# Merging the two row-normalisation statistic chains of the last dense stage into one per step, with a new order of work on the Pool and Vector engines

A Trainium2 kernel in raw Bass, reviewed for correctness before it was run.

## The reference

~~~python
import numpy as np
import jax
import jax.numpy as jnp
def _softmax(x, axis=-1):
    return jax.nn.softmax(x, axis=axis)
def _gelu(x):
    return jax.nn.gelu(x, approximate=True)
def _silu(x):
    return jax.nn.silu(x)
def _sigmoid(x):
    return jax.nn.sigmoid(x)
def _layernorm(x, axis=-1, eps=1e-05):
    m = jnp.mean(x, axis=axis, keepdims=True)
    v = jnp.var(x, axis=axis, keepdims=True)
    return (x - m) / jnp.sqrt(v + eps)
def _scatter_add(tgt, idx, src, axis=0):
    return tgt.at[idx].add(src)
def _segment_sum(src, seg, n):
    return jax.ops.segment_sum(src, seg, n)
kernel_name = 'mk_gnn_resnorm_d2_gnn_r64_f189a7'
def setup_inputs(seed: int=0):
    np.random.seed(seed)
    _w = jnp.asarray
    def _rec_inputs():
        import jax
        import jax.numpy as jnp
        _gk = jax.random.key(seed)
        x = -0.0003713 + 1 * jax.random.normal(jax.random.fold_in(_gk, 1), (50000, 256), jnp.float32)
        src = jax.random.randint(jax.random.fold_in(_gk, 2), (12500,), 0, 50000, jnp.int32)
        dst = jax.random.randint(jax.random.fold_in(_gk, 3), (12500,), 0, 50000, jnp.int32)
        _o = jnp.argsort(dst, stable=True)
        src = src[_o]
        dst = dst[_o]
        edge_attr_256 = 0.000133148 + 1.00009 * jax.random.normal(jax.random.fold_in(_gk, 12), (12500, 256), jnp.float32)
        edge_attr_256_n2 = 0.000133148 + 1.00009 * jax.random.normal(jax.random.fold_in(_gk, 13), (12500, 256), jnp.float32)
        edge_type_2 = jax.random.randint(jax.random.fold_in(_gk, 15), (12500,), 0, 2, jnp.int32)
        return (x, src, dst, edge_attr_256, edge_attr_256_n2, edge_type_2)
    x, src, dst, edge_attr_256, edge_attr_256_n2, edge_type_2 = _rec_inputs()
    def _L0_gnn_setup():
        import jax, jax.numpy as jnp
        import numpy as np
        N, E, H = (50000, 6250, 256)
        EPS = 1e-05
        def _bn(h, g, b):
            mean = h.mean(0)
            var = h.var(0)
            return (h - mean) * jax.lax.rsqrt(var + EPS) * g + b
        key = jax.random.key(seed)
        ks = jax.random.split(key, 12)
        s = 1.0 / np.sqrt(H)
        return {'x': jax.random.normal(ks[0], (N, H), jnp.float32), 'edge_index': jax.random.randint(ks[1], (2, E), 0, N, jnp.int32), 'edge_attr': jax.random.normal(ks[2], (E, H), jnp.float32), 'bases': jax.random.normal(ks[3], (E, H), jnp.float32), 'W_pre': jax.random.normal(ks[4], (H, H), jnp.float32) * s, 'b_pre': jnp.zeros((H,), jnp.float32), 'W1': jax.random.normal(ks[5], (H, H), jnp.float32) * s, 'b1': jnp.zeros((H,), jnp.float32), 'g1': jnp.ones((H,), jnp.float32), 'be1': jnp.zeros((H,), jnp.float32), 'W2': jax.random.normal(ks[6], (H, H), jnp.float32) * s, 'b2': jnp.zeros((H,), jnp.float32), 'g2': jnp.ones((H,), jnp.float32), 'be2': jnp.zeros((H,), jnp.float32)}
    _L0_gnn_all = _L0_gnn_setup()
    _L0_gnn_in = {k: v for k, v in _L0_gnn_all.items() if k in ('W_pre', 'b_pre', 'W1', 'b1', 'g1', 'be1', 'W2', 'b2', 'g2', 'be2')}
    del _L0_gnn_all
    def _L1_gnn_setup():
        import jax, jax.numpy as jnp
        import numpy as np
        N_NODES = 10000
        N_EDGES = 5000
        D = 256
        D_OUT = 256
        NUM_REL = 2
        key = jax.random.key(seed)
        ks = jax.random.split(key, 16)
        s = 1.0 / np.sqrt(D)
        inp = {}
        inp['feat'] = jax.random.normal(ks[0], (N_NODES, D), dtype=jnp.float32)
        inp['src'] = jax.random.randint(ks[1], (N_EDGES,), 0, N_NODES, dtype=jnp.int32)
        inp['dst'] = jax.random.randint(ks[2], (N_EDGES,), 0, N_NODES, dtype=jnp.int32)
        inp['rel'] = jax.random.randint(ks[3], (N_EDGES,), 0, NUM_REL, dtype=jnp.int32)
        inp['W_rel'] = jax.random.normal(ks[4], (NUM_REL, D, D), dtype=jnp.float32) * s
        inp['b_rel'] = jax.random.normal(ks[5], (NUM_REL, D), dtype=jnp.float32) * s
        inp['W_ih'] = jax.random.normal(ks[6], (4 * D, D), dtype=jnp.float32) * s
        inp['b_ih'] = jax.random.normal(ks[7], (4 * D,), dtype=jnp.float32) * s
        inp['b_hh'] = jax.random.normal(ks[8], (4 * D,), dtype=jnp.float32) * s
        h = D // 2
        inp['W1'] = jax.random.normal(ks[9], (h, D), dtype=jnp.float32) * s
        inp['b1'] = jax.random.normal(ks[10], (h,), dtype=jnp.float32) * s
        inp['W2'] = jax.random.normal(ks[11], (h, h), dtype=jnp.float32) * (1.0 / np.sqrt(h))
        inp['b2'] = jax.random.normal(ks[12], (h,), dtype=jnp.float32) * (1.0 / np.sqrt(h))
        inp['W3'] = jax.random.normal(ks[13], (D_OUT, h), dtype=jnp.float32) * (1.0 / np.sqrt(h))
        inp['b3'] = jax.random.normal(ks[14], (D_OUT,), dtype=jnp.float32) * (1.0 / np.sqrt(h))
        return inp
    _L1_gnn_all = _L1_gnn_setup()
    _L1_gnn_in = {k: v for k, v in _L1_gnn_all.items() if k in ('W_rel', 'b_rel', 'W_ih', 'b_ih', 'b_hh', 'W1', 'b1', 'W2', 'b2', 'W3', 'b3')}
    del _L1_gnn_all
    return {'x': x, 'src': src, 'dst': dst, 'edge_attr_256': edge_attr_256, 'edge_attr_256_n2': edge_attr_256_n2, 'edge_type_2': edge_type_2, 'L0_gnn_W_pre': _L0_gnn_in['W_pre'], 'L0_gnn_b_pre': _L0_gnn_in['b_pre'], 'L0_gnn_W1': _L0_gnn_in['W1'], 'L0_gnn_b1': _L0_gnn_in['b1'], 'L0_gnn_g1': _L0_gnn_in['g1'], 'L0_gnn_be1': _L0_gnn_in['be1'], 'L0_gnn_W2': _L0_gnn_in['W2'], 'L0_gnn_b2': _L0_gnn_in['b2'], 'L0_gnn_g2': _L0_gnn_in['g2'], 'L0_gnn_be2': _L0_gnn_in['be2'], 'L1_gnn_W_rel': _L1_gnn_in['W_rel'], 'L1_gnn_b_rel': _L1_gnn_in['b_rel'], 'L1_gnn_W_ih': _L1_gnn_in['W_ih'], 'L1_gnn_b_ih': _L1_gnn_in['b_ih'], 'L1_gnn_b_hh': _L1_gnn_in['b_hh'], 'L1_gnn_W1': _L1_gnn_in['W1'], 'L1_gnn_b1': _L1_gnn_in['b1'], 'L1_gnn_W2': _L1_gnn_in['W2'], 'L1_gnn_b2': _L1_gnn_in['b2'], 'L1_gnn_W3': _L1_gnn_in['W3'], 'L1_gnn_b3': _L1_gnn_in['b3']}
def reference(x, src, dst, edge_attr_256, edge_attr_256_n2, edge_type_2, L0_gnn_W_pre, L0_gnn_b_pre, L0_gnn_W1, L0_gnn_b1, L0_gnn_g1, L0_gnn_be1, L0_gnn_W2, L0_gnn_b2, L0_gnn_g2, L0_gnn_be2, L1_gnn_W_rel, L1_gnn_b_rel, L1_gnn_W_ih, L1_gnn_b_ih, L1_gnn_b_hh, L1_gnn_W1, L1_gnn_b1, L1_gnn_W2, L1_gnn_b2, L1_gnn_W3, L1_gnn_b3):
    import jax
    import jax.numpy as jnp
    def _L0_gnn_ref(x, edge_index, edge_attr, bases, W_pre, b_pre, W1, b1, g1, be1, W2, b2, g2, be2):
        import jax, jax.numpy as jnp
        import numpy as np
        N, E, H = (50000, 6250, 256)
        EPS = 1e-05
        def _bn(h, g, b):
            mean = h.mean(0)
            var = h.var(0)
            return (h - mean) * jax.lax.rsqrt(var + EPS) * g + b
        src_idx, dst_idx = (edge_index[0], edge_index[1])
        edge_feat = jax.nn.gelu((x[src_idx] + edge_attr) @ W_pre + b_pre, approximate=False) * bases
        aggr = jax.ops.segment_sum(edge_feat, dst_idx, num_segments=N)
        y = x + aggr
        h = jnp.maximum(_bn(y @ W1 + b1, g1, be1), 0.0)
        h = jnp.maximum(_bn(h @ W2 + b2, g2, be2), 0.0)
        return y + h
    def _L1_gnn_ref(feat, src, dst, rel, W_rel, b_rel, W_ih, b_ih, b_hh, W1, b1, W2, b2, W3, b3):
        import jax, jax.numpy as jnp
        import numpy as np
        N_NODES = 10000
        N_EDGES = 5000
        D = 256
        D_OUT = 256
        NUM_REL = 2
        n_nodes = feat.shape[0]
        S = feat[src]
        def edge_nn(x, W, b):
            h = jax.nn.relu(x @ W.T + b)
            return jax.nn.relu(h @ W.T + b)
        msgs = jnp.zeros_like(S)
        for r in range(W_rel.shape[0]):
            msgs = jnp.where((rel == r)[:, None], edge_nn(S, W_rel[r], b_rel[r]), msgs)
        agg = jax.ops.segment_sum(msgs, dst, num_segments=n_nodes)
        gates = agg @ W_ih.T + b_ih + b_hh
        i, f, g, o = jnp.split(gates, 4, axis=-1)
        c = jax.nn.sigmoid(i) * jnp.tanh(g)
        hn = jax.nn.sigmoid(o) * jnp.tanh(c)
        x = jax.nn.relu(hn @ W1.T + b1)
        x = jax.nn.relu(x @ W2.T + b2)
        return x @ W3.T + b3
    edge_index = jnp.stack([src, dst])
    x = _layernorm(x + _L0_gnn_ref(x, edge_index, edge_attr_256, edge_attr_256_n2, L0_gnn_W_pre, L0_gnn_b_pre, L0_gnn_W1, L0_gnn_b1, L0_gnn_g1, L0_gnn_be1, L0_gnn_W2, L0_gnn_b2, L0_gnn_g2, L0_gnn_be2), axis=-1)
    x = _layernorm(x + _L1_gnn_ref(x, src, dst, edge_type_2, L1_gnn_W_rel, L1_gnn_b_rel, L1_gnn_W_ih, L1_gnn_b_ih, L1_gnn_b_hh, L1_gnn_W1, L1_gnn_b1, L1_gnn_W2, L1_gnn_b2, L1_gnn_W3, L1_gnn_b3), axis=-1)
    return x
_drawn_inputs = setup_inputs
def setup_inputs(seed=0):
    import zlib
    import numpy as np
    out = dict(_drawn_inputs(seed))
    spreads = {'L0_gnn_b_pre': (0.0, 0.423),
     'L0_gnn_b1': (0.0, 0.8),
     'L0_gnn_g1': (1.0, 0.2),
     'L0_gnn_be1': (0.0, 0.317),
     'L0_gnn_b2': (0.0, 0.8),
     'L0_gnn_g2': (1.0, 0.2),
     'L0_gnn_be2': (0.0, 0.1)}
    factors = {'L1_gnn_W_rel': 3.206,
     'L1_gnn_b_rel': 8.0,
     'L1_gnn_W_ih': 2.732,
     'L1_gnn_b_ih': 8.0,
     'L1_gnn_b_hh': 8.0,
     'L1_gnn_W1': 2.715}
    for name, (base, spread) in spreads.items():
        noise = np.random.default_rng([zlib.crc32(name.encode()), seed]).standard_normal(out[name].shape)
        drawn = base * np.exp(spread * noise) if base else spread * noise
        out[name] = jnp.asarray(drawn.astype(out[name].dtype))
    for name, factor in factors.items():
        out[name] = (out[name] * factor).astype(out[name].dtype)
    return out
~~~

## The kernel before

This version passed the check below.

Parts that the change does not touch are left out, as marked.

~~~python
from contextlib import ExitStack, contextmanager
import numpy as np
import concourse.bass as bass
from concourse import mybir
F32 = mybir.dt.float32
F32R = mybir.dt.float32r
I32 = mybir.dt.int32
ALU = mybir.AluOpType
ACT = mybir.ActivationFunctionType
P = 128
F = 256
C = F // P
J = 4
B = J * P
EPS = 1e-5
NO_NODE = -5.0
REL, IH, M1, M2, M3, NBLK = 0, 8, 20, 22, 23, 25
GATES = 3
GATE_ROWS = (0, 2, 3)
class Shapes:
    def __init__(self, nodes, edges):
        self.N, self.E = nodes, edges
# ... lines 23 to 49 left out
def setup(nc, A, K, S):
    with ExitStack() as c:
        used = c.enter_context(stage_semaphores(nc))
        def sb(name, shape, dt=F32):
            return c.enter_context(nc.sbuf_tensor(name, shape, dt))
        def sem(name):
            used.append(nc.alloc_semaphore(name))
# ... lines 57 to 80 left out
        wt = c.enter_context(nc.psum_tensor("wt", [P, 28, P], F32))
        small = c.enter_context(nc.psum_tensor("small", [P, 512], F32))
# ... lines 83 to 240 left out
def edges0(nc, A, K, S):
    with ExitStack() as c:
        used = c.enter_context(stage_semaphores(nc))
        def sb(name, shape, dt=F32):
            return c.enter_context(nc.sbuf_tensor(name, shape, dt))
        def sem(name):
            used.append(nc.alloc_semaphore(name))
# ... lines 248 to 260 left out
        pT = [c.enter_context(nc.psum_tensor(f"pT{n}", [P, C, B], F32)) for n in range(2)]
        pU = c.enter_context(nc.psum_tensor("pU", [P, J, F], F32))
        pS = [c.enter_context(nc.psum_tensor(f"pS{n}", [P, 512], F32)) for n in range(2)]
# ... lines 264 to 273 left out
        LAST = S.EB - 1
# ... lines 275 to 344 left out
        def _(pe):
# ... lines 346 to 352 left out
            def dense(k, b):
                pe.wait_ge(lo_done, k + 1)
                wait(pe, gelu_done, k)
                for j in range(J):
                    pe.matmul(pU[:, j], K.ones[0:1, :], K.rows_h[0:1, 0, :], start=True, stop=False)
                    pe.matmul(pU[:, j], K.ones[0:1, :], K.rows_l[0:1, 0, :], start=False, stop=False)
                    for cc in range(C):
                        cols = slice(j * P, (j + 1) * P)
                        last = mm3(pe, pU[:, j], (e_h[:, b, cc, cols], e_l[:, b, cc, cols]),
                                   (K.w0_h[:, 0, cc], K.w0_l[:, 0, cc]), False, cc == C - 1)
                last.then_inc(u_done, 1)
            def segments(k, b, first=False):
                for j in range(tiles(k)):
                    t = J * k + j
# ... lines 367 to 381 left out
            for cc in range(C):
                for j in range(J):
                    last = pe.transpose(pT[0][:, cc, j * P:(j + 1) * P], e_in[:, 0, j, cc * P:(cc + 1) * P], K.ident[:])
            last.then_inc(turned, 1)
            pe.wait_ge(first_sum, 1)
            dense(0, 0)
# ... lines 388 to 398 left out
        def _(act):
            def hi(k, b):
                act.wait_ge(turned, k + 1)
                act.wait_ge(u_done, k)
                act.activation(e_h[:, b], pT[b][:], ACT.Copy).then_inc(hi_done, 1)
            def gelus(k, b):
                act.wait_ge(u_done, k + 1)
                act.wait_ge(msg_done, k)
                act.activation(gelu[:, b], pU[:], ACT.Gelu).then_inc(gelu_done, 1)
            def out(k, b, first=False):
                for j in range(tiles(k)):
                    act.wait_ge(tile_sum, J * k + j + 1)
                    if j == 0 and not first:
                        act.wait_ge(stored[b], (k - b) * 8)
                    act.activation(sums[:, b, j], pS[j % 2][:, 0:F], ACT.Copy).then_inc(tile_out, 1)
            act.wait_ge(turned, 1)
            act.activation(e_h[:, 0], pT[0][:], ACT.Copy).then_inc(hi_done, 1)
            for k, b in ((0, 0), (1, 1)):
                if k:
                    gelus(k, b)
                else:
                    act.wait_ge(u_done, 1)
                    act.activation(gelu[:, 0], pU[:], ACT.Gelu).then_inc(gelu_done, 1)
                hi(k + 1, 1 - b)
# ... lines 423 to 431 left out
        def _(dve):
            def add(k, b):
                dve.wait_ge(in_full[b], in_sum(k, b))
                dve.wait_ge(got_full[b], 16 * J * ((k - b) // 2 + 1) if isinstance(k, int) else (k - b) * 32 + 64)
                dve.tensor_tensor(out=e_in[:, b], in0=got[:, b], in1=attr[:, b], op=ALU.add).then_inc(added, 1)
            def in_sum(k, b):
                if isinstance(k, int):
                    return 48 * ((k - b) // 2 + 1)
                return (k - b) * 24 + 48
            def message(k, b):
                dve.wait_ge(gelu_done, k + 1)
                dve.tensor_tensor(out=msg[:, b], in0=gelu[:, b], in1=bases[:, b], op=ALU.mult).then_inc(msg_done, 1)
            def lo(k, b):
                dve.wait_ge(hi_done, k + 1)
                dve.tensor_tensor(out=e_l[:, b], in0=pT[b][:], in1=e_h[:, b].bitcast(F32), op=ALU.subtract).then_inc(lo_done, 1)
            def mask(k, b, first=False):
                if not first:
                    dve.wait_ge(tile_out, J * k - J)
# ... lines 450 to 470 left out
def scatter0(nc, A, K, S):
    with ExitStack() as c:
        used = c.enter_context(stage_semaphores(nc))
        def sem(name):
            used.append(nc.alloc_semaphore(name))
            return used[-1]
        rows = c.enter_context(nc.sbuf_tensor("sc_rows", [P, 2, 2, F], F32))
        idx = c.enter_context(nc.sbuf_tensor("sc_idx", [P, 2, 2], I32))
# ... lines 479 to 500 left out
        def _(pool):
            pool.wait_ge(K.copied, 32)
            def scatter(s, b, first=False):
                if not first:
                    pool.wait_ge(done[b], 16 * (s - b))
# ... lines 506 to 511 left out
                for j in range(2):
                    pool.indirect_dma_start(
                        out=A["y"], out_offset=bass.IndirectOffsetOnAxis(ap=idx[:, b, j:j + 1], axis=0),
                        in_=rows[:, b, j], in_offset=None, compute_op=ALU.add).then_inc(done[b], 16)
            scatter(0, 0, True)
            scatter(1, 1, True)
# ... lines 518 to 545 left out
def bn_coefficients(nc, sem, sb, K, which, stats, name):
# ... lines 547 to 551 left out
    def on_vector(dve):
# ... lines 553 to 555 left out
        dve.wait_ge(step, 1)
        dve.tensor_scalar(out=var[:], in0=mv[:, :, 1], scalar1=EPS, scalar2=None, op0=ALU.add).then_inc(var_ready, 1)
        dve.tensor_tensor(out=tmp[:, 0], in0=mv[:, :, 0], in1=b, op=ALU.add).then_inc(step, 1)
        dve.wait_ge(step, 2)
        dve.tensor_tensor(out=tmp[:, 1], in0=b, in1=tmp[:, 0], op=ALU.subtract)
        dve.wait_ge(rstd_ready, 1)
        dve.tensor_tensor(out=coef[:, 0], in0=g, in1=rstd[:], op=ALU.mult).then_inc(step, 1)
        dve.wait_ge(step, 3)
        dve.tensor_tensor(out=tmp[:, 0], in0=tmp[:, 1], in1=coef[:, 0], op=ALU.mult).then_inc(step, 1)
        dve.wait_ge(step, 4)
        dve.tensor_tensor(out=coef[:, 1], in0=tmp[:, 0], in1=be, op=ALU.add).then_inc(ready, 1)
    def on_pool(pool):
        pool.wait_ge(var_ready, 1)
        pool.tensor_tensor(out=rstd[:], in0=var[:], in1=K.minus_half[:, 0:C], op=ALU.pow).then_inc(rstd_ready, 1)
    return coef, ready, on_vector, on_pool
def dense1(nc, A, K, S):
    with ExitStack() as c:
        used = c.enter_context(stage_semaphores(nc))
        def sb(name, shape, dt=F32):
            return c.enter_context(nc.sbuf_tensor(name, shape, dt))
        def sem(name):
            used.append(nc.alloc_semaphore(name))
# ... lines 578 to 581 left out
        pT = [c.enter_context(nc.psum_tensor(f"d1_pT{n}", [P, C, B], F32)) for n in range(2)]
        pH = [c.enter_context(nc.psum_tensor(f"d1_pH{n}", [P, C, B], F32)) for n in range(2)]
# ... lines 584 to 591 left out
        def _(sp):
# ... lines 593 to 595 left out
            def step(k, q):
                y_next, h_now = (k + 5, k - 1) if isinstance(k, int) else (sp.snap(k + 5), sp.snap(k - 1))
                if real(k + 5) and real(k + 1):
                    sp.wait_ge(turned, k + 2)
                    sp.dma_start(y[:, (q + 1) % 4], rows(y_next)).then_inc(full[(q + 1) % 4], 16)
                if real(k - 1):
# ... lines 602 to 608 left out
        def _(pe):
            pe.sem_inc(product, 1)
            def turn(k, q):
# ... lines 612 to 614 left out
                for cc in range(C):
                    for j in range(J):
                        at = j * F + cc * P
                        last = pe.transpose(pT[b][:, cc, j * P:(j + 1) * P], y[:, q, at:at + P], K.ident[:])
                last.then_inc(turned, 1)
            def multiply(k, q):
                b = q % 2
# ... lines 622 to 639 left out
        def _(act):
            act.sem_inc(h_done, 2)
            def hi(k, b):
                act.wait_ge(turned, k + 1)
                wait(act, product, k)
                act.activation(y_h[:, b], pT[b][:], ACT.Copy).then_inc(hi_done, 1)
# ... lines 646 to 663 left out
        def _(dve):
            def lo(k, b):
                dve.wait_ge(hi_done, k + 1)
                dve.tensor_tensor(out=y_l[:, b], in0=pT[b][:], in1=y_h[:, b].bitcast(F32), op=ALU.subtract).then_inc(lo_done, 1)
            def stats(k, b, tail=False):
                dve.wait_ge(product, k + 2)
# ... lines 670 to 687 left out
def dense2(nc, A, K, S):
    with ExitStack() as c:
        used = c.enter_context(stage_semaphores(nc))
        def sb(name, shape, dt=F32):
            return c.enter_context(nc.sbuf_tensor(name, shape, dt))
        def sem(name):
            used.append(nc.alloc_semaphore(name))
# ... lines 695 to 702 left out
        pH = [c.enter_context(nc.psum_tensor(f"d2_pH{n}", [P, C, B], F32)) for n in range(2)]
# ... lines 704 to 713 left out
        def _(sp):
# ... lines 715 to 723 left out
            def step(k, q):
                h1_next, sums_next, h_now = ((k + 6, k + 4, k - 1) if isinstance(k, int) else
                                             (sp.snap(k + 6), sp.snap(k + 4), sp.snap(k - 1)))
                if real(k + 6) and real(k + 2):
                    sp.wait_ge(relu_done, k + 3)
                    load_h1(h1_next, (q + 2) % 4)
                if real(k + 4) and real(k):
# ... lines 731 to 755 left out
        def _(act):
            act.sem_inc(h_done, 2)
            act.wait_ge(coef_ready, 1)
            def relu(k, q):
                act.wait_ge(full[q], 4 * (k - q) + 16)
                wait(act, lo_done, k - 1)
                for cc in range(C):
                    last = act.activation(r[:, q % 2, cc], h1[:, q, cc * B:(cc + 1) * B], ACT.Relu,
                                          bias=coef[:, 1, cc:cc + 1], scale=coef[:, 0, cc:cc + 1])
                last.then_inc(relu_done, 1)
            def out(k, q):
                act.wait_ge(stats_done, k + 1)
# ... lines 768 to 783 left out
        def _(pool):
            coef_pool(pool)
            def subtract_half(k, q):
# ... lines 787 to 791 left out
                pool.tensor_copy(idx[:, q:q + 1], K.target[:, bass.ds(k, 1)])
                pool.tensor_scalar(out=half[:, q], in0=sums[:, q], scalar1=-0.5, scalar2=None, op0=ALU.mult).then_inc(halved, 1)
                pool.wait_ge(halved, k + 1)
                pool.sem_inc(pool_past, 1)
                pool.indirect_dma_start(
                    out=A["y"], out_offset=bass.IndirectOffsetOnAxis(ap=idx[:, q:q + 1], axis=0),
                    in_=half[:, q], in_offset=None, compute_op=ALU.add).then_inc(added[q], 16)
            for k, q in quarters(0):
                subtract_half(k, q)
# ... lines 801 to 808 left out
        def _(dve):
            coef_vector(dve)
            def parts(k, b):
                dve.wait_ge(relu_done, k + 1)
                wait(dve, product, k)
                dve.sem_inc(dve_past, 1)
                dve.tensor_copy(r_h[:, b], r[:, b]).then_inc(hi_done, 1)
                dve.wait_ge(hi_done, k + 1)
                dve.tensor_tensor(out=r_l[:, b], in0=r[:, b], in1=r_h[:, b].bitcast(F32), op=ALU.subtract).then_inc(lo_done, 1)
            def stats(k, b, tail=False):
                dve.wait_ge(product, k + 2)
# ... lines 820 to 835 left out
            stats(S.NB - 2, 0)
            stats(S.NB - 1, 1, True)
def row_stats(dve, stats, rows, done):
    for j in range(J):
        last = dve.bn_stats(stats[:, j], rows[:, j])
    last.then_inc(done, 1)
def row_moments(dve, mv, stats, past, done):
    dve.sem_inc(past, 1)
    for j in range(J):
        last = dve.bn_aggr(mv[:, j], stats[:, j])
    last.then_inc(done, 1)
def dense3(nc, A, K, S):
    with ExitStack() as c:
        used = c.enter_context(stage_semaphores(nc))
        def sb(name, shape, dt=F32):
            return c.enter_context(nc.sbuf_tensor(name, shape, dt))
        def sem(name):
            used.append(nc.alloc_semaphore(name))
            return used[-1]
        h2 = sb("d3_h2", [P, 4, C * B])
        y = sb("d3_y", [P, 4, J * F])
        r = sb("d3_r", [P, 2, C, B])
        s = sb("d3_s", [P, 2, J, F])
        x1 = sb("d3_x1", [P, 4, J, F])
        u = sb("d3_u", [P, 4, J, F])
        o = sb("d3_o", [P, 4, J, F])
        st1, st2 = sb("d3_st1", [P, 4, J, 6]), sb("d3_st2", [P, 4, J, 6])
        mv1, mv2 = sb("d3_mv1", [P, 4, J, 2]), sb("d3_mv2", [P, 4, J, 2])
        v1, v2 = sb("d3_v1", [P, 4, J]), sb("d3_v2", [P, 4, J])
        rs1, rs2 = sb("d3_rs1", [P, 4, J]), sb("d3_rs2", [P, 4, J])
        nm, nb = sb("d3_nm", [P, 4, J]), sb("d3_nb", [P, 4, J])
        pN = [c.enter_context(nc.psum_tensor(f"d3_pN{n}", [P, J, F], F32)) for n in range(2)]
        h2_full, y_full = [sem(f"d3_h2_full{n}") for n in range(4)], [sem(f"d3_y_full{n}") for n in range(4)]
        x1_out, o_out = ([sem(f"d3_x1_out{n}") for n in range(4)],
                               [sem(f"d3_o_out{n}") for n in range(4)])
        relu_done, turned, s_done, st1_done, mv1_done, v1_done, rs1_done, x1_done = (
            sem("d3_relu"), sem("d3_turned"), sem("d3_s_done"), sem("d3_st1_done"), sem("d3_mv1_done"),
            sem("d3_v1_done"), sem("d3_rs1_done"), sem("d3_x1_done"))
        dve_past = sem("d3_dve_past")
        u_done, st2_done, mv2_done, v2_done, rs2_done, nb_done, o_done, past = (
            sem("d3_u_done"), sem("d3_st2_done"), sem("d3_mv2_done"), sem("d3_v2_done"), sem("d3_rs2_done"),
            sem("d3_nb_done"), sem("d3_o_done"), sem("d3_past"))
        coef, coef_ready, coef_vector, coef_pool = bn_coefficients(nc, sem, sb, K, 1, K.stats2, "bn2")
        block = c.enter_context(nc.Block())
        real = batch_of(S)
        @block.sync
        def _(sp):
            rows = node_rows(A["y"], S)
            x1_rows, out_rows = node_rows(A["x1"], S), node_rows(A["out"], S)
            def load_h2(k, q):
                sp.dma_start(h2[:, q], A["h2"][bass.ds(k, 1)].rearrange("o p f -> (o p) f")).then_inc(h2_full[q], 16)
            def load_y(k, q):
                sp.dma_start(y[:, q], rows(k)).then_inc(y_full[q], 16)
            def at(k):
                return k if isinstance(k, int) else sp.snap(k)
            def fresh(k):
                return slice(S.dup, P) if isinstance(k, int) and k == S.NB - 1 else slice(0, P)
            for q in range(4):
                load_h2(q, q)
                load_y(q, q)
            def step(k, q):
                h2_next, y_next, x1_now, o_now = at(k + 7), at(k + 6), at(k + 1), at(k - 1)
                if real(k + 7) and real(k + 3):
                    sp.wait_ge(relu_done, k + 4)
                    load_h2(h2_next, (q + 3) % 4)
                if real(k + 6) and real(k + 2):
                    sp.wait_ge(s_done, k + 3)
                    load_y(y_next, (q + 2) % 4)
                if real(k + 1):
                    sp.wait_ge(x1_done, k + 2)
                    b, some = (q + 1) % 4, fresh(k + 1)
                    sp.dma_start(x1_rows(x1_now)[some], x1[some, b].rearrange("p j f -> p (j f)")).then_inc(x1_out[b], 16)
                if real(k - 1):
                    sp.wait_ge(o_done, k)
                    b, some = (q - 1) % 4, fresh(k - 1)
                    sp.dma_start(out_rows(o_now)[some], o[some, b].rearrange("p j f -> p (j f)")).then_inc(o_out[b], 16)
# ... lines 912 to 916 left out
        def _(pe):
            def turn(k, b):
                pe.wait_ge(relu_done, k + 1)
                wait(pe, s_done, k - 1)
                for j in range(J):
                    for cc in range(C):
                        last = pe.transpose(pN[b][:, j, cc * P:(cc + 1) * P], r[:, b, cc, j * P:(j + 1) * P], K.ident[:])
                last.then_inc(turned, 1)
            turn(0, 0)
            turn(1, 1)
            with pe.Fori(0, (S.NB - 2) // 2) as i:
                for k, b in halves(i):
                    turn(k + 2, b)
        @block.scalar
        def _(act):
            act.wait_ge(coef_ready, 1)
            def relu(k, q):
                act.wait_ge(h2_full[q], 4 * (k - q) + 16)
                wait(act, turned, k - 1)
                for cc in range(C):
                    last = act.activation(r[:, q % 2, cc], h2[:, q, cc * B:(cc + 1) * B], ACT.Relu,
                                          bias=coef[:, 1, cc:cc + 1], scale=coef[:, 0, cc:cc + 1])
                last.then_inc(relu_done, 1)
            def normed(k, q):
                act.wait_ge(nb_done, k + 1)
                wait(act, o_out[q], 4 * (k - q))
                for j in range(J):
                    last = act.activation(o[:, q, j], u[:, q, j], ACT.Identity, bias=nb[:, q, j:j + 1],
                                          scale=rs2[:, q, j:j + 1])
                last.then_inc(o_done, 1)
            def step(k, q):
                if real(k + 3):
                    relu(k + 3, (q + 3) % 4)
                if real(k - 1):
                    normed(k - 1, (q - 1) % 4)
            batch_steps(act, S, step, 4)
        @block.gpsimd
        def _(pool):
            coef_pool(pool)
            def rstd(k, b, mv, mv_done, v, v_done, rs, rs_done):
                pool.wait_ge(mv_done, k + 1)
                pool.sem_inc(past, 1)
                pool.tensor_scalar(out=v[:, b], in0=mv[:, b, :, 1], scalar1=EPS, scalar2=None, op0=ALU.add).then_inc(v_done, 1)
                pool.wait_ge(v_done, k + 1)
                pool.tensor_tensor(out=rs[:, b], in0=v[:, b], in1=K.minus_half[:, 0:J], op=ALU.pow).then_inc(rs_done, 1)
            def first(k, q):
                rstd(k, q, mv1, mv1_done, v1, v1_done, rs1, rs1_done)
            def second(k, q):
                b = q
                pool.wait_ge(mv2_done, k + 1)
                pool.sem_inc(past, 1)
                pool.tensor_scalar(out=nm[:, b], in0=mv2[:, b, :, 0], scalar1=-1.0, scalar2=None, op0=ALU.mult)
                rstd(k, b, mv2, mv2_done, v2, v2_done, rs2, rs2_done)
                pool.wait_ge(rs2_done, k + 1)
                pool.tensor_tensor(out=nb[:, b], in0=nm[:, b], in1=rs2[:, b], op=ALU.mult).then_inc(nb_done, 1)
            def add_base(k, q):
                pool.wait_ge(x1_done, k + 1)
                wait(pool, o_done, k - 3)
                wide = K.base[:].rearrange("p (o f) -> p o f", o=1).to_broadcast([P, J, F])
                pool.tensor_tensor(out=u[:, q], in0=x1[:, q], in1=wide, op=ALU.add).then_inc(u_done, 1)
            def step(k, q):
                if real(k - 1):
                    second(k - 1, (q - 1) % 4)
                if real(k + 2):
                    first(k + 2, (q + 2) % 4)
                if real(k + 1):
                    add_base(k + 1, (q + 1) % 4)
            batch_steps(pool, S, step, 4)
        @block.vector
        def _(dve):
            coef_vector(dve)
            def add(k, q):
                b = q % 2
                dve.wait_ge(turned, k + 1)
                dve.wait_ge(y_full[q], 4 * (k - q) + 16)
                wait(dve, x1_done, k - 1)
                dve.scalar_tensor_tensor(out=s[:, b], in0=y[:, q].rearrange("p (j f) -> p j f", j=J), scalar=2.0,
                                         in1=pN[b][:], op0=ALU.mult, op1=ALU.add).then_inc(s_done, 1)
                dve.wait_ge(s_done, k + 1)
                row_stats(dve, st1[:, q], s[:, b], st1_done)
                dve.wait_ge(st1_done, k + 1)
                row_moments(dve, mv1[:, q], st1[:, q], dve_past, mv1_done)
            def normed(k, q):
                dve.wait_ge(rs1_done, k + 1)
                wait(dve, x1_out[q], 4 * (k - q))
                for j in range(J):
                    last = dve.tensor_scalar(out=x1[:, q, j], in0=s[:, q % 2, j], scalar1=mv1[:, q, j, 0:1],
                                             scalar2=rs1[:, q, j:j + 1], op0=ALU.subtract, op1=ALU.mult)
                last.then_inc(x1_done, 1)
            def second(k, q):
                dve.wait_ge(u_done, k + 1)
                row_stats(dve, st2[:, q], u[:, q], st2_done)
                dve.wait_ge(st2_done, k + 1)
                row_moments(dve, mv2[:, q], st2[:, q], dve_past, mv2_done)
            def step(k, q):
                if real(k + 2):
                    add(k + 2, (q + 2) % 4)
                if real(k + 1):
                    normed(k + 1, (q + 1) % 4)
                if real(k):
                    second(k, q)
            batch_steps(dve, S, step, 4)
def edges1(nc, A, K, S):
    with ExitStack() as c:
        used = c.enter_context(stage_semaphores(nc))
        def sb(name, shape, dt=F32):
            return c.enter_context(nc.sbuf_tensor(name, shape, dt))
        def sem(name):
            used.append(nc.alloc_semaphore("e1_" + name))
            return used[-1]
        def part(name, shape):
            return sb(name + "_h", shape, F32R), sb(name + "_l", shape, F32R)
        xs, xd = sb("e1_xs", [P, 2, J, F]), sb("e1_xd", [P, 2, J, F])
        idx = sb("e1_idx", [P, 3, 2, J], I32)
        dst_row, rel_row = sb("e1_dst_row", [P, 2, B], I32), sb("e1_rel_row", [P, 2, B], I32)
        has_rel = sb("e1_has_rel", [P, 2, 2, B])
        has_k = sb("e1_has_k", [2, 2, B], F32R)
        same, cont = sb("e1_same", [P, 2, J, P]), sb("e1_cont", [P, 2, J, P])
        xt = part("e1_xt", [P, C, B])
        hid = [sb(f"e1_hid{r}", [P, C, B]) for r in range(2)]
        hidp = [part(f"e1_hidp{r}", [P, C, B]) for r in range(2)]
        msg = sb("e1_msg", [P, J, F])
        agg = sb("e1_agg", [P, C, B])
        aggp = part("e1_aggp", [P, C, B])
        gate = [sb(f"e1_gate{g}", [P, C, B]) for g in range(GATES)]
        cell, cell_t, hn = sb("e1_cell", [P, C, B]), sb("e1_cell_t", [P, C, B]), sb("e1_hn", [P, C, B])
        hnp = part("e1_hnp", [P, C, B])
        m1, m2 = sb("e1_m1", [P, B]), sb("e1_m2", [P, B])
# ... lines 1045 to 1049 left out
        pX = c.enter_context(nc.psum_tensor("pX", [P, C, B], F32))
        pR = c.enter_context(nc.psum_tensor("pR", [P, C, B], F32))
        pG = c.enter_context(nc.psum_tensor("pG", [P, C, B], F32))
        pM = c.enter_context(nc.psum_tensor("pM", [P, J, F], F32))
# ... lines 1054 to 1069 left out
        EB = S.EB
# ... lines 1071 to 1099 left out
        def _(pool):
            last_node = pool.to_reg(S.N - 1)
            def fetch(b, into, which, full):
                for j in range(J):
                    pool.indirect_dma_start(
                        out=into[:, b, j], out_offset=None, in_=A["x1"],
                        in_offset=bass.IndirectOffsetOnAxis(ap=idx[:, which, b, j:j + 1], axis=0),
                        bounds_check=last_node, oob_is_err=False).then_inc(full[b], 16)
            def mult(k, b, r):
                pool.wait_ge(relu_done, 2 * k + r + 1)
                wide = has_rel[:, b, r].rearrange("p (o n) -> p o n", o=1).to_broadcast([P, C, B])
                pool.tensor_tensor(out=hid[r][:], in0=hid[r][:], in1=wide, op=ALU.mult).then_inc(mult_done, 1)
            def step(k, b):
                if real(k + 1):
# ... lines 1114 to 1116 left out
                if real(k - 1):
                    pool.wait_ge(mv_done, k)
                    pool.sem_inc(past, 1)
                    pool.tensor_scalar(out=v[:], in0=mv[:, :, 1], scalar1=EPS, scalar2=None, op0=ALU.add).then_inc(v_done, 1)
                    pool.wait_ge(v_done, k)
                    pool.tensor_tensor(out=rs[:], in0=v[:], in1=K.minus_half[:, 0:J], op=ALU.pow).then_inc(rs_done, 1)
                if real(k + 2):
                    if not (isinstance(k, int) and k < 0):
                        pool.wait_ge(turned, k + 1)
                        pool.sem_inc(past, 1)
                    pool.tensor_copy(idx[:, 0, b], K.src[:, bass.ds((k + 2) * J, J)]).then_inc(idx_src, 1)
# ... lines 1128 to 1130 left out
                if real(k + 1):
                    mult(k + 1, 1 - b, 1)
                    if not (isinstance(k, int) and k < 1):
                        pool.wait_ge(u_done, k)
                        pool.sem_inc(past, 1)
                    pool.tensor_copy(idx[:, 1, 1 - b], K.dst_gather[:, bass.ds((k + 1) * J, J)]).then_inc(idx_dst, 1)
# ... lines 1137 to 1139 left out
                if real(k - 1):
# ... lines 1141 to 1145 left out
                    pool.sem_inc(past, 1)
                    pool.wait_ge(o_done, k)
                    pool.sem_inc(past, 1)
                    for j in range(J):
# ... lines 1150 to 1153 left out
                if real(k):
                    pool.wait_ge(xd_full[b], 32 * (k - b) + 64)
                    pool.sem_inc(past, 1)
                    wide = K.b3[:].rearrange("p (o f) -> p o f", o=1).to_broadcast([P, J, F])
                    pool.tensor_tensor(out=xd[:, b], in0=xd[:, b], in1=wide, op=ALU.add).then_inc(biased, 1)
            steps(pool, step)
            for b in range(2):
                pool.wait_ge(o_out[b], 64 * ((EB - 1 - b) // 2 + 1))
        @block.tensor
        def _(pe):
            def turn(k, b):
                pe.wait_ge(xs_full[b], 32 * (k - b) + 64)
                wait(pe, carried, (k - 1) * J)
                for cc in range(C):
                    for j in range(J):
                        last = pe.transpose(pX[:, cc, j * P:(j + 1) * P], xs[:, b, j, cc * P:(cc + 1) * P], K.ident[:])
                last.then_inc(turned, 1)
            def relation(k, r):
                pe.wait_ge(xt_lo, k + 1)
                wait(pe, relu_done, 2 * k + r)
                for oc in range(C):
                    for ic in range(C):
# ... lines 1176 to 1179 left out
            def second_layer(k, b):
                pe.wait_ge(hid_lo, 2 * k + 2)
                wait(pe, u_done, k - 1)
                for j in range(J):
                    cols = slice(j * P, (j + 1) * P)
# ... lines 1185 to 1191 left out
            def segment_sums(k, b):
                pe.wait_ge(msg_done, k + 1)
                pe.wait_ge(xt_lo, min(k + 2, EB) if isinstance(k, int) else k + 2)
                for j in range(J):
                    for cc in range(C):
# ... lines 1197 to 1221 left out
            def mlp3(k):
                pe.wait_ge(m2_lo, k + 1)
                pe.wait_ge(msg_done, min(k + 2, EB) if isinstance(k, int) else k + 2)
                for j in range(J):
                    cols = slice(j * P, (j + 1) * P)
# ... lines 1227 to 1253 left out
        def _(act):
            def relation(k, r):
                act.wait_ge(rel_done, 2 * k + r + 1)
                wait(act, m_done, k)
                for cc in range(C):
                    last = act.activation(hid[r][:, cc], pR[:, cc], ACT.Relu, bias=K.rel_b[:, r * C + cc:r * C + cc + 1])
                last.then_inc(relu_done, 1)
            def relation_hi(k, r):
                act.wait_ge(mult_done, 2 * k + r + 1)
# ... lines 1263 to 1268 left out
            def step(k, b):
# ... lines 1270 to 1283 left out
                if real(k + 2):
                    act.wait_ge(turned, k + 3)
                    wait(act, rel_done, 2 * k + 4)
                    act.activation(xt[0][:], pX[:], ACT.Copy).then_inc(xt_hi, 1)
# ... lines 1288 to 1310 left out
        def _(dve):
            def low(parts, whole, hi_done, lo_done, count):
                dve.wait_ge(hi_done, count)
                dve.tensor_tensor(out=parts[1][:], in0=whole, in1=parts[0][:].bitcast(F32), op=ALU.subtract).then_inc(lo_done, 1)
            def masks(k, b):
                dve.wait_ge(rows_full[b], 16 * (k - b) + 32)
# ... lines 1317 to 1338 left out
            def step(k, b):
                if real(k - 1):
                    dve.wait_ge(y_done, k)
                    dve.wait_ge(biased, k)
                    wait(dve, o_done, k - 1)
                    dve.tensor_tensor(out=u[:], in0=pM[:], in1=xd[:, 1 - b], op=ALU.add).then_inc(u_done, 1)
                    dve.wait_ge(u_done, k)
                    row_stats(dve, st, u, st_done)
                if real(k + 1):
# ... lines 1348 to 1353 left out
                if real(k - 1):
                    dve.wait_ge(rs_done, k)
                    if not (isinstance(k, int) and k < 3):
                        dve.wait_ge(o_out[1 - b], (k - 1 - (1 - b)) * 32)
                    for j in range(J):
                        last = dve.tensor_scalar(out=o[:, 1 - b, j], in0=u[:, j], scalar1=mv[:, j, 0:1],
                                                 scalar2=rs[:, j:j + 1], op0=ALU.subtract, op1=ALU.mult)
                    last.then_inc(o_done, 1)
                if real(k):
                    dve.wait_ge(gate_on, GATES * k + 2)
                    dve.tensor_tensor(out=cell[:], in0=gate[0][:], in1=gate[1][:], op=ALU.mult).then_inc(cell_done, 1)
                if real(k + 1):
                    low(hidp[1], hid[1][:], hid_hi, hid_lo, 2 * k + 4)
                if real(k + 2):
                    low(xt, pX[:], xt_hi, xt_lo, k + 3)
                if real(k):
                    dve.wait_ge(gate_on, GATES * k + GATES)
                    dve.wait_ge(cell_on, k + 1)
                    dve.tensor_tensor(out=hn[:], in0=gate[2][:], in1=cell_t[:], op=ALU.mult).then_inc(hn_done, 1)
                    low(hnp, hn[:], hn_hi, hn_lo, k + 1)
                    low(m1p, m1[:], m1_hi, m1_lo, k + 1)
                if real(k + 1):
                    carry(k + 1, 1 - b)
                if real(k):
                    low(m2p, m2[:], m2_hi, m2_lo, k + 1)
                if real(k + 1):
                    low(aggp, agg[:], agg_hi, agg_lo, k + 2)
            dve.memset(agg[:], 0.0).then_inc(agg_clear, 1)
            dve.wait_ge(agg_clear, 1)
            steps(dve, step)
class Persistent:
    def __init__(self, nc, c, S):
        def sb(name, shape, dt=F32):
            return c.enter_context(nc.sbuf_tensor("k_" + name, shape, dt))
        self.ident = sb("ident", [P, P])
        self.ones = sb("ones", [P, P], F32R)
        self.w0_h, self.w0_l = sb("w0_h", [P, 3, C, F], F32R), sb("w0_l", [P, 3, C, F], F32R)
        self.wl_h, self.wl_l = sb("wl_h", [P, NBLK, P], F32R), sb("wl_l", [P, NBLK, P], F32R)
        self.rows_h, self.rows_l = sb("rows_h", [2, 2, F], F32R), sb("rows_l", [2, 2, F], F32R)
        self.src, self.dst_gather = sb("src", [P, S.TC], I32), sb("dst_gather", [P, S.TC], I32)
        self.target = sb("target", [P, S.TC], I32)
        self.dst_f = sb("dst_f", [P, S.TC])
        self.prev, self.prev_row = sb("prev", [P, S.TC]), sb("prev_row", [P, S.TC])
        self.part_i, self.part, self.is_last = sb("part_i", [P, 1], I32), sb("part", [P, 1]), sb("is_last", [P, 1])
        self.minus_half = sb("minus_half", [P, J])
        self.rel_b, self.m_b, self.gate_b = sb("rel_b", [P, 2 * C]), sb("m_b", [P, 2]), sb("gate_b", [P, GATES * C])
        self.bn = sb("bn", [P, 6, C])
        self.b3, self.base = sb("b3", [P, F]), sb("base", [P, F])
        self.stats, self.stats2 = sb("stats", [P, C, S.NB, 6]), sb("stats2", [P, C, S.NB, 6])
        self.copied = c.enter_context(nc.semaphore("copied"))
def build(nc, A, nodes, edges):
    S = Shapes(nodes, edges)
    for name, shape in (("y", (S.N + S.ET * P, F)), ("x1", (S.N, F)), ("sums", (S.TC * P, F)),
                        ("h1", (S.NB, P, C * B)), ("h2", (S.NB, P, C * B))):
        A[name] = nc.dram_tensor(f"scratch_{name}", shape, F32, kind="Internal").ap()
    with ExitStack() as c:
        K = Persistent(nc, c, S)
        for stage in (setup, edges0, scatter0, dense1, dense2, dense3, edges1):
            stage(nc, A, K, S)
_INS = {"x": "x", "src": "src", "dst": "dst", "attr": "edge_attr_256", "bases": "edge_attr_256_n2",
        "rel": "edge_type_2", "W_pre": "L0_gnn_W_pre", "b_pre": "L0_gnn_b_pre", "W1": "L0_gnn_W1", "b1": "L0_gnn_b1",
        "g1": "L0_gnn_g1", "be1": "L0_gnn_be1", "W2": "L0_gnn_W2", "b2": "L0_gnn_b2", "g2": "L0_gnn_g2",
        "be2": "L0_gnn_be2", "W_rel": "L1_gnn_W_rel", "b_rel": "L1_gnn_b_rel", "W_ih": "L1_gnn_W_ih",
        "b_ih": "L1_gnn_b_ih", "b_hh": "L1_gnn_b_hh", "M_W1": "L1_gnn_W1", "M_b1": "L1_gnn_b1", "M_W2": "L1_gnn_W2",
        "M_b2": "L1_gnn_b2", "M_W3": "L1_gnn_W3", "M_b3": "L1_gnn_b3"}
def kernel(**inputs):
    import concourse.bacc as bacc
    from concourse.bass_utils import run_bass_kernel_spmd
    nc = bacc.Bacc("TRN2", target_bir_lowering=False, num_devices=1)
    arrays, A = {}, {}
    for short, name in _INS.items():
        a = np.ascontiguousarray(inputs[name])
        arrays[f"in_{name}"] = a
        A[short] = nc.dram_tensor(f"in_{name}", a.shape, mybir.dt.from_np(a.dtype), kind="ExternalInput").ap()
    nodes, edges = inputs["x"].shape[0], inputs["src"].shape[0]
    A["out"] = nc.dram_tensor("out_0", (nodes, F), F32, kind="ExternalOutput").ap()
# ... lines 1430 to 1432 left out
~~~

## The change

Each step of `dense3` handles two layer norms: the first for batch k+2 and the second for batch k. The change lets them share one set of moment, variance and reciprocal-root tiles of width `2 * J`, so that Pool does one epsilon add and one `pow` per step instead of two of each. Vector work is reordered so that other operations lie between a producer and its same-engine consumer. The ends of the pipeline, where only one norm is live, use a slice chosen by `both(k)`.

~~~diff
--- before.py
+++ after.py
@@ -859,26 +859,24 @@
         x1 = sb("d3_x1", [P, 4, J, F])
         u = sb("d3_u", [P, 4, J, F])
         o = sb("d3_o", [P, 4, J, F])
         st1, st2 = sb("d3_st1", [P, 4, J, 6]), sb("d3_st2", [P, 4, J, 6])
-        mv1, mv2 = sb("d3_mv1", [P, 4, J, 2]), sb("d3_mv2", [P, 4, J, 2])
-        v1, v2 = sb("d3_v1", [P, 4, J]), sb("d3_v2", [P, 4, J])
-        rs1, rs2 = sb("d3_rs1", [P, 4, J]), sb("d3_rs2", [P, 4, J])
+        mv, v, rs = sb("d3_mv", [P, 4, 2 * J, 2]), sb("d3_v", [P, 4, 2 * J]), sb("d3_rs", [P, 4, 2 * J])
         nm, nb = sb("d3_nm", [P, 4, J]), sb("d3_nb", [P, 4, J])
         pN = [c.enter_context(nc.psum_tensor(f"d3_pN{n}", [P, J, F], F32)) for n in range(2)]
         h2_full, y_full = [sem(f"d3_h2_full{n}") for n in range(4)], [sem(f"d3_y_full{n}") for n in range(4)]
         x1_out, o_out = ([sem(f"d3_x1_out{n}") for n in range(4)],
                                [sem(f"d3_o_out{n}") for n in range(4)])
-        relu_done, turned, s_done, st1_done, mv1_done, v1_done, rs1_done, x1_done = (
-            sem("d3_relu"), sem("d3_turned"), sem("d3_s_done"), sem("d3_st1_done"), sem("d3_mv1_done"),
-            sem("d3_v1_done"), sem("d3_rs1_done"), sem("d3_x1_done"))
-        dve_past = sem("d3_dve_past")
-        u_done, st2_done, mv2_done, v2_done, rs2_done, nb_done, o_done, past = (
-            sem("d3_u_done"), sem("d3_st2_done"), sem("d3_mv2_done"), sem("d3_v2_done"), sem("d3_rs2_done"),
-            sem("d3_nb_done"), sem("d3_o_done"), sem("d3_past"))
+        relu_done, turned, s_done, st1_done, st2_done, x1_done, u_done, o_done = (
+            sem("d3_relu"), sem("d3_turned"), sem("d3_s_done"), sem("d3_st1_done"), sem("d3_st2_done"),
+            sem("d3_x1_done"), sem("d3_u_done"), sem("d3_o_done"))
+        mv_done, v_done, rs_done, nb_done, past, dve_past = (
+            sem("d3_mv_done"), sem("d3_v_done"), sem("d3_rs_done"), sem("d3_nb_done"), sem("d3_past"), sem("d3_dve_past"))
         coef, coef_ready, coef_vector, coef_pool = bn_coefficients(nc, sem, sb, K, 1, K.stats2, "bn2")
         block = c.enter_context(nc.Block())
         real = batch_of(S)
+        def both(k):
+            return slice(0 if real(k + 2) else J, 2 * J if real(k) else J)
         @block.sync
         def _(sp):
             rows = node_rows(A["y"], S)
             x1_rows, out_rows = node_rows(A["x1"], S), node_rows(A["out"], S)
@@ -941,9 +939,9 @@
                 act.wait_ge(nb_done, k + 1)
                 wait(act, o_out[q], 4 * (k - q))
                 for j in range(J):
                     last = act.activation(o[:, q, j], u[:, q, j], ACT.Identity, bias=nb[:, q, j:j + 1],
-                                          scale=rs2[:, q, j:j + 1])
+                                          scale=rs[:, q, J + j:J + j + 1])
                 last.then_inc(o_done, 1)
             def step(k, q):
                 if real(k + 3):
                     relu(k + 3, (q + 3) % 4)
@@ -952,70 +950,68 @@
             batch_steps(act, S, step, 4)
         @block.gpsimd
         def _(pool):
             coef_pool(pool)
-            def rstd(k, b, mv, mv_done, v, v_done, rs, rs_done):
-                pool.wait_ge(mv_done, k + 1)
+            def deviations(k, q):
+                now = both(k)
+                pool.wait_ge(mv_done, k + 3)
                 pool.sem_inc(past, 1)
-                pool.tensor_scalar(out=v[:, b], in0=mv[:, b, :, 1], scalar1=EPS, scalar2=None, op0=ALU.add).then_inc(v_done, 1)
-                pool.wait_ge(v_done, k + 1)
-                pool.tensor_tensor(out=rs[:, b], in0=v[:, b], in1=K.minus_half[:, 0:J], op=ALU.pow).then_inc(rs_done, 1)
-            def first(k, q):
-                rstd(k, q, mv1, mv1_done, v1, v1_done, rs1, rs1_done)
-            def second(k, q):
-                b = q
-                pool.wait_ge(mv2_done, k + 1)
-                pool.sem_inc(past, 1)
-                pool.tensor_scalar(out=nm[:, b], in0=mv2[:, b, :, 0], scalar1=-1.0, scalar2=None, op0=ALU.mult)
-                rstd(k, b, mv2, mv2_done, v2, v2_done, rs2, rs2_done)
-                pool.wait_ge(rs2_done, k + 1)
-                pool.tensor_tensor(out=nb[:, b], in0=nm[:, b], in1=rs2[:, b], op=ALU.mult).then_inc(nb_done, 1)
+                if real(k):
+                    pool.tensor_scalar(out=nm[:, q], in0=mv[:, q, J:2 * J, 0], scalar1=-1.0, scalar2=None, op0=ALU.mult)
+                pool.tensor_scalar(out=v[:, q, now], in0=mv[:, q, now, 1], scalar1=EPS, scalar2=None, op0=ALU.add).then_inc(v_done, 1)
+                pool.wait_ge(v_done, k + 3)
+                pool.tensor_tensor(out=rs[:, q, now], in0=v[:, q, now], in1=K.minus_half[:, now], op=ALU.pow).then_inc(rs_done, 1)
+                if real(k):
+                    pool.wait_ge(rs_done, k + 3)
+                    pool.tensor_tensor(out=nb[:, q], in0=nm[:, q], in1=rs[:, q, J:2 * J], op=ALU.mult).then_inc(nb_done, 1)
             def add_base(k, q):
                 pool.wait_ge(x1_done, k + 1)
                 wait(pool, o_done, k - 3)
                 wide = K.base[:].rearrange("p (o f) -> p o f", o=1).to_broadcast([P, J, F])
                 pool.tensor_tensor(out=u[:, q], in0=x1[:, q], in1=wide, op=ALU.add).then_inc(u_done, 1)
             def step(k, q):
-                if real(k - 1):
-                    second(k - 1, (q - 1) % 4)
-                if real(k + 2):
-                    first(k + 2, (q + 2) % 4)
                 if real(k + 1):
                     add_base(k + 1, (q + 1) % 4)
+                if real(k + 2) or real(k):
+                    deviations(k, q)
             batch_steps(pool, S, step, 4)
         @block.vector
         def _(dve):
             coef_vector(dve)
             def add(k, q):
-                b = q % 2
                 dve.wait_ge(turned, k + 1)
                 dve.wait_ge(y_full[q], 4 * (k - q) + 16)
                 wait(dve, x1_done, k - 1)
-                dve.scalar_tensor_tensor(out=s[:, b], in0=y[:, q].rearrange("p (j f) -> p j f", j=J), scalar=2.0,
-                                         in1=pN[b][:], op0=ALU.mult, op1=ALU.add).then_inc(s_done, 1)
-                dve.wait_ge(s_done, k + 1)
-                row_stats(dve, st1[:, q], s[:, b], st1_done)
-                dve.wait_ge(st1_done, k + 1)
-                row_moments(dve, mv1[:, q], st1[:, q], dve_past, mv1_done)
+                dve.scalar_tensor_tensor(out=s[:, q % 2], in0=y[:, q].rearrange("p (j f) -> p j f", j=J), scalar=2.0,
+                                         in1=pN[q % 2][:], op0=ALU.mult, op1=ALU.add).then_inc(s_done, 1)
             def normed(k, q):
-                dve.wait_ge(rs1_done, k + 1)
+                dve.wait_ge(rs_done, k + 1)
                 wait(dve, x1_out[q], 4 * (k - q))
+                before = (q - 2) % 4
                 for j in range(J):
-                    last = dve.tensor_scalar(out=x1[:, q, j], in0=s[:, q % 2, j], scalar1=mv1[:, q, j, 0:1],
-                                             scalar2=rs1[:, q, j:j + 1], op0=ALU.subtract, op1=ALU.mult)
+                    last = dve.tensor_scalar(out=x1[:, q, j], in0=s[:, q % 2, j], scalar1=mv[:, before, j, 0:1],
+                                             scalar2=rs[:, before, j:j + 1], op0=ALU.subtract, op1=ALU.mult)
                 last.then_inc(x1_done, 1)
-            def second(k, q):
-                dve.wait_ge(u_done, k + 1)
-                row_stats(dve, st2[:, q], u[:, q], st2_done)
-                dve.wait_ge(st2_done, k + 1)
-                row_moments(dve, mv2[:, q], st2[:, q], dve_past, mv2_done)
             def step(k, q):
                 if real(k + 2):
                     add(k + 2, (q + 2) % 4)
+                if real(k):
+                    dve.wait_ge(u_done, k + 1)
+                    row_stats(dve, st2[:, q], u[:, q], st2_done)
                 if real(k + 1):
                     normed(k + 1, (q + 1) % 4)
-                if real(k):
-                    second(k, q)
+                if real(k + 2):
+                    dve.wait_ge(s_done, k + 3)
+                    row_stats(dve, st1[:, q], s[:, q % 2], st1_done)
+                if real(k + 2) or real(k):
+                    if real(k):
+                        dve.wait_ge(st2_done, k + 1)
+                    if real(k + 2):
+                        dve.wait_ge(st1_done, k + 3)
+                    dve.sem_inc(dve_past, 1)
+                    for j in range(both(k).start, both(k).stop):
+                        last = dve.bn_aggr(mv[:, q, j], st1[:, q, j] if j < J else st2[:, q, j - J])
+                    last.then_inc(mv_done, 1)
             batch_steps(dve, S, step, 4)
 def edges1(nc, A, K, S):
     with ExitStack() as c:
         used = c.enter_context(stage_semaphores(nc))
@@ -1394,9 +1390,9 @@
         self.target = sb("target", [P, S.TC], I32)
         self.dst_f = sb("dst_f", [P, S.TC])
         self.prev, self.prev_row = sb("prev", [P, S.TC]), sb("prev_row", [P, S.TC])
         self.part_i, self.part, self.is_last = sb("part_i", [P, 1], I32), sb("part", [P, 1]), sb("is_last", [P, 1])
-        self.minus_half = sb("minus_half", [P, J])
+        self.minus_half = sb("minus_half", [P, 2 * J])
         self.rel_b, self.m_b, self.gate_b = sb("rel_b", [P, 2 * C]), sb("m_b", [P, 2]), sb("gate_b", [P, GATES * C])
         self.bn = sb("bn", [P, 6, C])
         self.b3, self.base = sb("b3", [P, F]), sb("base", [P, F])
         self.stats, self.stats2 = sb("stats", [P, C, S.NB, 6]), sb("stats2", [P, C, S.NB, 6])
~~~

## The check

The check is the build for the chip, then a run in the instruction-level simulator with its race detector on. The run must end, and the outputs must be finite and agree with the reference within bounds. The ways it can end:

A. it passes
B. a data race: two accesses to the same memory (SBUF, PSUM or DRAM) that nothing orders, a PSUM bank conflict among them
C. a semaphore race: a wait that different increments can meet, or an increment or clear that is not ordered with a wait and can change what the wait sees
D. deadlock or hang: instructions wait on each other for ever, whether the build finds the cycle, the simulator stops, or the run times out
E. NaN or inf turns up in an output or on the way
F. wrong values: finite, but they differ from the reference by more than the check allows
G. a read of memory that was never written or still holds another tile's data, or an access out of bounds
H. the build refuses the kernel: no space, an operand or instruction that the hardware rules do not allow, or a check of the builder such as low-precision accumulation
I. the chip stops the program with an error

## The review, before the run

**Slot mapping.** Step k fills slot q of `mv`, `v` and `rs`. The lower half belongs to batch k+2 and the upper half to batch k.
- `normed(k+1)` runs in step k and reads `before = (q - 2) % 4` of its own q. That is slot (k-1)%4, where step k-1 put batch k+1.
- ACT reads `rs[:, q, J + j:J + j + 1]` for its own batch, which is the upper half of that step.
- `s[:, q % 2]` in the late `row_stats` has the parity of batch k+2.

All three indices are right.

**Counts.** DVE increments `mv_done` once per step from k=-2 to NB-1, NB+2 times in all, and Pool waits for `k + 3`: 1 at k=-2 and NB+2 at the end. `v_done` and `rs_done` count the same way. `normed(b)` waits for `rs_done >= b + 1`, which step b-2 reaches. `nb_done` rises only when `real(k)`, so it is k+1 after step k, as ACT expects. `st1_done` and `s_done` reach k+3 in step k; `st2_done` reaches k+1, and `u_done` reaches k+1 in Pool step k-1. Each of the four chain semaphores has one incrementing engine.

**Deadlock.** DVE step k needs `u_done` k+1 (`add_base(k)`, Pool step k-1) and `rs_done` k+2 (`deviations(k-1)`). Pool step k first needs `x1_done` k+2 from the middle of DVE step k, then `mv_done` k+3 from its end. `add_base` now precedes `deviations`, so the order agrees with DVE. `o_done >= k-2` comes from ACT step k-2, which needs Pool only through step k-3. At the start, DVE -2 yields `mv_done`=1, Pool -2 `rs_done`=1, DVE -1 `x1_done`=1 and Pool -1 `u_done`=1. No cycle appears.

**Reuse after four steps.**
- `rs` lower half: read by `normed(k-2)` in DVE step k-3, covered by Pool's `x1_done` wait.
- `rs` upper half and `nb`: ACT `normed(k-4)` needs `o_done >= k-3`. `add_base(k+1)` waits for k-2. At k=NB-1 there is no `add_base`, but the one before waited for NB-4, which is exactly k-3.
- `mv`: Pool's reads in step k-4 finish before `rs_done` k-1, and DVE has waited for at least k+1 even in the last step.
- `s`: `add(k+2)` waits for `x1_done` k+1, after both the statistics and the normalisation of batch k.
- `u`: DVE's statistics precede `mv_done`, which Pool awaits before a later `add_base` reuses the slot.
- `x1`: Pool's read is covered by `u_done` and the store by `x1_out`.
- `nm`, `v`, `st1` and `st2` are reused on their own engine behind the same round trip.

**Same-engine reads after writes.** The Trainium skill's VectorE page says program order alone does not make these safe. `s` has `s_done`, the statistics have `st1_done`/`st2_done`, and `mv` returns to DVE through Pool and `rs_done`. On Pool, `v_done` guards `pow` and `rs_done` guards the `nb` product. `nm` precedes the operation carrying `v_done`.

**Ends.** For k=-2 and -1 `both` gives 0:4; for NB-2 and NB-1 it gives 4:8; otherwise 0:8. The aggregation, epsilon add and `pow` all use that range, and every consumer reads only a half that was written.

**PSUM and space.** The `pN` handoff keeps `s_done` and `turned`, and each `pN` fills two whole banks. SBUF grows only by 16 bytes per partition in `minus_half`; the merged tiles total the same size. Fewer semaphores are allocated, and the tuple unpackings match in number and order.

**Numerics.** The arithmetic per element is unchanged, with the same epsilon, exponent and operand order.

**Least trusted.** `K.minus_half` is now `[P, 2 * J]`, and `K.minus_half[:, now]` reads columns 4:8, while the fill in `setup` is not shown and did not change. A fill through `[:]` covers it; one limited to `0:J` would give a read of unwritten memory. A full-tile fill is by far the natural form. `batch_steps` is also hidden, but ACT already needed steps -3 to NB, which include all steps used here.

A 89%, B 3%, C 1%, D 2%, E 1%, F 1%, G 2%, H 1%, I 0%.

Forecast: A.

## The result

The version passed the check.

## Why

The pass agrees with the trace of the visible code. The riskiest places and what holds each follow.

**Slot of the first norm.** Step k puts batch k+2 in the lower half of slot k%4. `normed` for batch b runs in step b-1, while b was aggregated in step b-2, so `before = (q - 2) % 4` names the right slot. Without that shift, `normed(0)` in step -1 would read slot 0. Step -2 fills slot 2 and step -1 fills slot 3, so slot 0 would still be unwritten. Later trips would read the statistics of the batch two before, because slot b%4 was last filled by step b-4 with batch b-2. This slip was not run.

**One count for two norms.** DVE raises `mv_done` once per step from k=-2, so `pool.wait_ge(mv_done, k + 3)` asks for 1 at k=-2 and NB+2 at k=NB-1. `v_done` and `rs_done` count the same way. `dve.wait_ge(rs_done, k + 1)` in `normed(k)` is met by step k-2. For the steps from k=0 on, keeping the old `k + 1` on Pool's `mv_done` wait would have asked for two counts too few, so nothing there would have held Pool until the aggregation of step k had finished (not run).

**Same-engine dependencies.** The Trainium skill's VectorE page says the pipeline drain does not make a read after a write safe without a semaphore. The new order puts other work between `s` and its statistics and between the second statistics and `bn_aggr`, but keeps the waits: `dve.wait_ge(s_done, k + 3)` before the first statistics, and the two `st1_done`/`st2_done` waits before `bn_aggr`. On Pool, `v_done` precedes `pow`, and `pool.wait_ge(rs_done, k + 3)` precedes the product into `nb`.

**Reuse after four steps.** In step k, Pool overwrites the upper half of `rs`, which held batch k-4. ACT is finished with it once `o_done` reaches k-3. `add_base(k+1)` waits for k-2. In step NB-1 there is no `add_base`, and the previous one waited for NB-4, exactly enough. The lower half held batch k-2. `pool.wait_ge(x1_done, k + 1)` inside `add_base(k+1)` asks for k+2, well past its reader.

**The buffer `s`.** Statistics on `s` now come after `normed(k+1)` instead of straight after `add`. The two batches use different parities. `wait(dve, x1_done, k - 1)` keeps `add(k+2)` from overwriting batch k before it is normalised.

**No cycle.** DVE step k needs from Pool only `u_done` k+1 and `rs_done` k+2, both products of Pool step k-1. Pool step k needs `x1_done` k+2 and `mv_done` k+3 from DVE step k, in the order in which DVE makes them.

**Ends of the pipeline.** `both(k)` gives 0:4 in the first two steps and 4:8 in the last two. Aggregation, epsilon add and `pow` share that range. A fixed 0:8 would have aggregated an unwritten `st2` slot in step -2 (not run).

**The exponent tile.** `K.minus_half` was widened to `2 * J` to match `K.minus_half[:, now]`. Its fill is among the lines left out. The pass settles that columns 4:8 held a usable exponent, because every second norm of `dense3` takes its `rs` from them and the output agreed with the reference.

The evidence does not show whether the merge made the stage faster. The bodies of `batch_steps` and `real` are also left out, so the step range is inferred from the uses in the code.

## On a chip

The pass does not show whether the merged chain is faster on a chip, nor whether the Pool `pow` gives the same bits there; no chip run or timing is shown. For same-engine ordering the code does not lean on the simulator alone, since each Vector read in the `dense3` steps of a result that Vector has just written waits on a semaphore.

## The review in hindsight

The forecast was right. The deciding steps were the slot mapping, "slot (k-1)%4, where step k-1 put batch k+1", and the reuse count at the last step, where "k=NB-1 there is no `add_base`, but the one before waited for NB-4, which is exactly k-3". Those are the places where the merge could have shifted an index or lost a wait, and both were worked out with numbers.

The least-trusted place, the fill of `minus_half`, was fairly chosen: the changed code newly depended on it, and it is among the lines left out. "A full-tile fill is by far the natural form" was a likelihood and not a check, but the review said the fill was not shown.

One sentence is brief. It says `nm`, `v`, `st1` and `st2` are reused "behind the same round trip". For `nm` the count k-1 from step k-4 alone does not cover the reuse, because the product into `nb` reads `nm` after that count has risen. The count k+1 that DVE has waited for comes from Pool step k-2, behind that product on Pool's queue, so the trip does cover it. A second path is `nb_done` to ACT, then `o_done` back to Pool in `add_base`. The conclusion stands.

## What to carry to other kernels

When two software-pipelined chains are merged into one, recompute every consumer's slot from the step that now writes it, and every wait from the step at which the shared counter starts. Check buffer reuse separately in the last steps, where the operation that carried the protecting wait may no longer run. After reordering work on one engine, keep the semaphore between each producer and its consumer: the skill's VectorE page says program order and the drain do not make that read safe.
